# A change to a kernel

A Trainium2 kernel in raw Bass. Each change is traced through the code before it is run; then its result is given, and at the end why.

## The inputs

The reference program's inputs, by name, type and shape:

~~~text
x: float32 [4, 512, 256]
ctx_768: float32 [4, 512, 192]
L0_xattn_Wq: float32 [256, 1024]
L0_xattn_Wk: float32 [192, 1024]
L0_xattn_Wv: float32 [192, 1024]
L0_xattn_Wo: float32 [1024, 256]
L0_xattn_bo: float32 [256]
L0_xattn_q_down: float32 [256, 32]
L0_xattn_q_up: float32 [32, 1024]
L0_xattn_q_alpha: float32 [1]
L0_xattn_k_down: float32 [192, 32]
L0_xattn_k_up: float32 [32, 1024]
L0_xattn_k_alpha: float32 [1]
L0_xattn_v_down: float32 [192, 32]
L0_xattn_v_up: float32 [32, 1024]
L0_xattn_v_alpha: float32 [1]
L0_xattn_o_down: float32 [1024, 32]
L0_xattn_o_up: float32 [32, 256]
L0_xattn_o_alpha: float32 [1]
L0_xattn_Wk_ipa: float32 [192, 1024]
L0_xattn_Wv_ipa: float32 [192, 1024]
L0_ffn_wg1: float32 [256, 64]
L0_ffn_bg1: float32 [64]
L0_ffn_wg2: float32 [64, 8]
L0_ffn_w_in: float32 [8, 256, 512]
L0_ffn_w_out: float32 [8, 512, 256]
L1_xattn_Wq: float32 [256, 512]
L1_xattn_Wk: float32 [192, 512]
L1_xattn_Wv: float32 [192, 512]
L1_xattn_Wout: float32 [512, 256]
L1_xattn_bout: float32 [256]
L1_ffn_w_gate: float32 [1024, 256]
L1_ffn_w_up: float32 [1024, 256]
L1_ffn_w_down: float32 [256, 1024]
~~~

## The kernel

This version passes the check below. Parts that the changes do not touch are left out, as marked.

~~~python
from contextlib import ExitStack
import concourse.bass as bass
from concourse import mybir
F32 = mybir.dt.float32
FR = mybir.dt.float32r
BF16 = mybir.dt.bfloat16
F16 = mybir.dt.float16
I32 = mybir.dt.int32
U32 = mybir.dt.uint32
ALU = mybir.AluOpType
ACT = mybir.ActivationFunctionType
AX = mybir.AxisListType
P = 128
BANK = 512
B, N, D = 4, 512, 256
C = 192
CR = C // 2
QT = N // P
TILES = B * QT
KC = D // P
DH = 64
RANK = 32
EPS = 1e-5
# ... lines 24 to 29 left out
    def __init__(self, sem, per=1, by=None):
        self.sem, self.per, self.by = sem, per, by
# ... lines 32 to 34 left out
    for s in signals:
        if s.by == by:
            eng.sem_inc(s.sem, 1)
class Turn:
    def __init__(self, sem, base):
        self.sem, self.base = sem, base
def turn_of(stats, group, nc, name, total):
    made = stats["turns"].setdefault(group, {})
    if name not in made:
        made[name] = [stats["scope"].enter_context(nc.semaphore(f"{group}_{name}")), 0]
    turn = Turn(made[name][0], made[name][1])
    made[name][1] += total
    return turn
class Chain:
    def __init__(self, eng, sem, start=0):
        self.eng, self.sem, self.n = eng, sem, start
    def link(self, ins, by=0):
        self.n += 1
        ins.then_inc(self.sem, 1)
        self.eng.wait_ge(self.sem, self.n)
def bcast(ap, n):
    p, a = ap.shape
    return ap.rearrange("p (a o) -> p a o", o=1).broadcast_to([p, a, n])
def pool_copy(pool, out, in_, one):
    p, m, n = in_.shape
# ... lines 60 to 68 stand in the diff
    def place(self):
        def sb(name, shape, dt):
            return self.room.enter_context(self.nc.sbuf_tensor(f"{self.tag}_{name}", shape, dt, side="right"))
# ... lines 72 to 78 stand in the diff
            return self.stats["scope"].enter_context(self.nc.semaphore(f"{self.tag}_{name}"))
        self.loaded = [turn_of(self.stats, "attn", self.nc, f"w_{n}_loaded", 16) for n in "qkv"]
        self.sums_ready, self.scale, self.rounded, self.ready = (sem(f"w_{n}") for n in ("sums_ready", "scale", "rounded", "ready"))
        self.chain = sem("w_chain")
# ... lines 83 to 105 stand in the diff
    def round(self, a):
        a.wait_ge(self.scale, 1)
        for k in range(3):
            a.activation(self.raw[k][:, :], self.raw[k][:, :], ACT.Copy, bias=self.MAGIC,
                         scale=self.wr[:, k:k + 1]).then_inc(self.rounded, 1)
    def bound(self, v, k):
        v.wait_ge(self.rounded, k + 1)
        self.ch.link(v.tensor_scalar(self.raw[k][:, :], self.raw[k][:, :], self.MAGIC + 1.0, self.MAGIC - 1.0, ALU.min, ALU.max))
    def write(self, v, k):
        v.tensor_scalar(self.W[k][:, :], self.raw[k][:, :], self.MAGIC, None, ALU.subtract).then_inc(self.ready, 1)
def attention(nc, tag, X, ident, identh, stats, w, ctx_t, heads, ipa, scratch, x_in=None, routed=None, ffn=None):
    HD = heads * DH
    PAIRS = heads // 2
    OC = HD // P
    HALVES = HD // BANK
    U = PAIRS * QT
    G = B * U
    KEYS = N - IPA if ipa else N
    HIPA = heads * IPA
    RING, PRING, PTS, SLOTS, VBANKS = 3, 8, 4, 2, 4
# ... lines 126 to 132 stand in the diff
        at.setdefault(step, []).append((kind, b, k))
    for b in range(B):
        s0 = b * U
        for c in range(1, PAIRS):
            plan(s0 + 4 * c - 4, "q", b, c)
            plan(s0 + 4 * c - 2, "k", b, c)
        if ipa:
            for kt, u in enumerate((5, 7, 17, 19)):
                plan(s0 + u, "v", b, 2 * kt + 1)
            if b + 1 < B:
                for kt, u in enumerate((21, 23, 33, 35)):
                    plan(s0 + u, "v", b + 1, 2 * kt)
            plan(s0 + U + 3, "i", b, 0)
        if b + 1 < B:
            plan(s0 + U - 7, "x", b + 1, 0)
            plan(s0 + U - 5, "x", b + 1, 1)
            plan(s0 + U - 4, "q", b + 1, 0)
            plan(s0 + U - 2, "k", b + 1, 0)
        for half in range(HALVES):
            t0 = s0 + 16 * half + 22
            for qt in range(QT):
                plan(t0 + 2 * qt, "o", b, half * QT + qt)
                plan(t0 + 2 * qt + 3, "y", b, half * QT + qt)
    v_jobs = [("v", 0, 2 * kt) for kt in range(QT)] if ipa else [("v", b, kt) for b in range(B - 1) for kt in range(QT)]
    first = [("x", 0, 0), ("x", 0, 1), ("q", 0, 0), ("k", 0, 0)]
# ... lines 158 to 164 stand in the diff
    NV = len(v_jobs) + len(first)
    outs = [u for u in jobs if u[0] == "o"]
    OUT = {u: n for n, u in enumerate(outs)}
    ctx = ExitStack()
    with ctx:
        def sb(name, shape, dt, within=ctx):
            return within.enter_context(nc.sbuf_tensor(f"{tag}_{name}", shape, dt))
        def sem(name, total):
            return turn_of(stats, "attn", nc, name, total)
        def ipa_sem(name):
            return sem(name, 0) if ipa else None
        def wait(eng, s, n):
            eng.wait_ge(s.sem, s.base + n)
        ps = ctx.enter_context(nc.psum_tensor(f"{tag}_ps", [P, 8, BANK], F32))
        S_BANK, O_BANK, PJ_BANK = 0, 4, 6
        PARTS = (("h", F16), ("l", BF16))
        WQ = [sb(f"WQ{s}", [P, 2, HD], dt) for s, dt in PARTS]
        WO = [sb(f"WO{s}", [P, OC, D], dt) for s, dt in PARTS]
        WK = [sb(f"WK{s}", [P, 2, HD], dt) for s, dt in PARTS]
        bias = sb("bias", [P, D], F32)
        XT = [sb(f"XT{s}", [P, KC, N], dt) for s, dt in PARTS]
        CT = [sb(f"CT{k}", [P, 3, N], F16) for k in range(2 if ipa else B)]
        Q = sb("Q", [P, SLOTS, 2, N], F16)
        K = sb("K", [P, SLOTS, 2, N], F16)
# ... lines 189 to 211 left out
        raw = [words[:, s * 2048:s * 2048 + 2 * HD] for s in range(2)]
# ... lines 213 to 233 left out
        w_loaded = [sem(f"w_{n}_loaded", 32 if ipa and n == "o" else 16) for n in WNAMES]
# ... lines 235 to 244 left out
        up_loaded = [ipa_sem(f"up_{n}_loaded") for n in WNAMES]
# ... lines 246 to 264 left out
        pt_loaded = [sem(f"pt_loaded{k}", 16 * TURNS * G // PTS) for k in range(PTS)]
# ... lines 266 to 269 left out
        pj_free = sem("pj_free", len(jobs))
        s_filled = sem("s_filled", G)
        max_ready = sem("max_ready", G)
        p_ready = sem("p_ready", 2 * G)
        pl_ready = sem("pl_ready", 2 * G)
        pv_done = sem("pv_done", G)
        o_rz = sem("o_rz", G // 2)
        o_ready = sem("o_ready", G // 2)
# ... lines 278 to 285 left out
        if ffn:
            ffn.signals()
        ln_links = ctx.enter_context(nc.semaphore(f"{tag}_ln_links"))
        def bank_of(u):
            n = JOB[u]
# ... lines 291 to 293 left out
        def _(sp):
            def weight(name):
                k = WNAMES.index(name)
                if k >= 2 and not (ipa and name == "o"):
                    wait(sp, w_split, k - 1)
                if ipa and name == "o":
                    wait(sp, up_split, 2)
                    for i in range(2):
                        sp.dma_start(late[i].rearrange("p (c n) -> p c n", n=D), w[name][:, 4 * i:4 * i + 4, :]).then_inc(w_loaded[k].sem, 16)
                    return
                sp.dma_start(raw[k % 2].rearrange("p (c n) -> p c n", n=w[name].shape[2]), w[name]).then_inc(w_loaded[k].sem, 16)
            def load_craw(b):
                if b == 1:
                    wait(sp, pj_filled, JOB["x", 0, 1] + 1)
# ... lines 308 to 319 left out
            def load_up(name):
                k = WNAMES.index(name)
                sp.dma_start(up_raw[name], w["up"][name]).then_inc(up_loaded[k].sem, 16)
            if ipa:
                sp.dma_start(down_raw[:, 0:256], w["down"][:, 0:256]).then_inc(down_loaded[0].sem, 16)
                load_up("v")
                sp.dma_start(alpha[:, :], w["alpha"]).then_inc(alpha_loaded.sem, 16)
                weight("v")
                sp.dma_start(ci, w["ipa_ctx"]).then_inc(ipa_loaded.sem, 16)
                sp.dma_start(WI, w["k_ipa"]).then_inc(ipa_loaded.sem, 16)
                load_craw(0)
                load_up("q")
                sp.dma_start(down_raw[:, 256:1792], w["down"][:, 256:1792]).then_inc(down_loaded[1].sem, 16)
                load_up("k")
                load_up("o")
                sp.dma_start(WJ, w["v_ipa"]).then_inc(ipa_v_loaded.sem, 16)
                weight("q")
                sp.dma_start(X[:, 0:QT, :], x_in[:, 0:QT, :]).then_inc(x_loaded.sem, 16)
                weight("k")
                weight("o")
                sp.dma_start(X[:, QT:TILES, :], x_in[:, QT:TILES, :]).then_inc(x_rest.sem, 16)
                sp.dma_start(bias[:, :], w["bias"]).then_inc(bias_loaded.sem, 16)
                store_ct(0)
                load_craw(1)
                wait(sp, vwo_copied, 1)
                sp.dma_start(scratch["vwo"], VWOT.rearrange("p (c n) -> p c n", n=D)).then_inc(vwo_stored.sem, 16)
                wait(sp, vwo_stored, 16)
                load_vwo(0)
            else:
                weight("v")
# ... lines 350 to 355 stand in the diff
                weight("q")
                load_ct(2)
                load_ct(3)
                weight("o")
                sp.dma_start(bias[:, :], w["bias"]).then_inc(bias_loaded.sem, 16)
                wait(sp, mixed, 2)
                load_parts(1)
            for n in range(G):
                b, u = n // U, n % U
                if ipa and n == 0:
                    wait(sp, w_split, 4)
                if n >= PTS:
                    wait(sp, pv_done, n - PTS + 1)
                each = 2 // TURNS
                for h in range(0, 2, each):
                    e = (2 * n + h) % PRING
                    wait(sp, pl_ready, 2 * n + h + each)
                    sp.dma_start_transpose(out=PT[n % PTS][:, h:h + each, :, :].rearrange("p h k n -> p (h k) n"),
                                           in_=PHL[:, e:e + each, :, :].rearrange("p r s n -> p (r s n)")).then_inc(pt_loaded[n % PTS].sem, 16)
                if ipa and u == 29 and b + 2 < B:
                    wait(sp, pj_filled, JOB["x", b + 1, 1] + 1)
                    wait(sp, ct_stored[b], 16)
# ... lines 378 to 385 stand in the diff
                if ipa and u == 18 and b:
                    wait(sp, pj_filled, JOB["y", b - 1, 2 * QT - 1] + 1)
                    load_vwo(b)
        @block.gpsimd
        def _(pool):
            for k in range(len(VH)):
                last = pool.memset(VH[k][:, :, :, DH:DH + 1], 1.0)
            last.then_inc(cleared.sem, 1)
            def lower(name):
                k = WNAMES.index(name)
                hi, lo = split_of[name]
                wait(pool, w_hi, k + 1)
                if ipa and name == "o":
                    for i in range(2):
                        c = slice(4 * i, 4 * i + 4)
                        last = pool.tensor_tensor(lo[:, c, :].rearrange("p c n -> p (c n)"), late[i],
                                                  hi[:, c, :].rearrange("p c n -> p (c n)"), ALU.subtract)
                    last.then_inc(w_split.sem, 1)
                    return
                pool.tensor_tensor(lo[:, :, :].rearrange("p c n -> p (c n)"), raw[k % 2],
                                   hi[:, :, :].rearrange("p c n -> p (c n)"), ALU.subtract).then_inc(w_split.sem, 1)
            def split_ct(b):
                t = CT[b % 2][:, :, :]
                wait(pool, ct_hi, b + 1)
# ... lines 410 to 423 left out
            for n in range(G):
# ... lines 425 to 432 left out
                if u == 8:
                    wait(pool, bias_loaded, 16)
                    wait(pool, xn_ready, b + 1)
                    xb = X[:, b * QT:(b + 1) * QT, :]
# ... lines 437 to 439 left out
        def _(pe):
            mm = pe.matmul
            def lora(name):
                k = WNAMES.index(name)
# ... lines 444 to 459 left out
            def bank(u):
                n = JOB[u]
                ahead = VBANKS if n < NV else 2
                if n >= ahead:
                    wait(pe, pj_free, n - ahead + 1)
# ... lines 465 to 484 left out
            def project_q(b, c):
                if c == 0:
                    wait(pe, pj_free, JOB["x", b, 1] + 1)
# ... lines 488 to 515 left out
            def project_y(b, k):
                half, qt = k // QT, k % QT
                wait(pe, pj_free, JOB["o", b, k] + 1)
# ... lines 519 to 529 left out
            RUN = {"v": project_v, "x": turn_x, "q": project_q, "k": project_k, "o": turn_out, "y": project_y,
                   "i": lambda b, k: turn_image(b),
                   "s": lambda b, k: ffn.sums(pe, bank(("s", b, k))).then_inc(pj_filled.sem, 1)}
            def scores(n):
                c, qt = n // QT, n % QT
                if qt == 0:
                    wait(pe, pj_free, JOB["k", n // U, c % PAIRS] + 1)
                if n >= 2:
                    wait(pe, p_ready, 2 * (n - 1))
                for m, (i, j) in enumerate(((0, 0), (0, 1), (1, 0))):
                    for h in range(2):
                        r = slice(h * DH, (h + 1) * DH)
# ... lines 542 to 544 left out
            def weigh(n):
# ... lines 546 to 549 left out
                if ipa and n % 16 == 0:
                    wait(pe, pj_free, JOB["v", b, 2 * (QT - 1) + n // 16 % 2] + 1)
                vh, vl = VH[b % len(VH)], VL[b % len(VH)]
                for h in range(2):
                    m = (2 * (n % 2) + h) * (DH + 1)
                    o = ps[:, O_BANK + n // 2 % 2, m:m + DH + 1]
                    for kt in range(QT):
                        r = slice(0, P - (N - KEYS) if kt == QT - 1 else P)
# ... lines 558 to 562 left out
            def image_kv(j, W, ready):
                wait(pe, (ipa_loaded, ipa_v_loaded)[j], 32 - 16 * j)
                for c in range(OC):
                    for kc in range(2):
                        last = mm(ps[:, 6 + j, c * B * IPA:(c + 1) * B * IPA], W[:, kc, c * P:(c + 1) * P], ci[:, kc, :],
# ... lines 568 to 611 left out
            for g in range(G + TAIL):
                if ipa and g == 1:
                    wait(pe, vwo_copied, 1)
                if g < G:
# ... lines 616 to 620 left out
                if LAG <= g < G + LAG:
                    weigh(g - LAG)
        @block.scalar
        def _(a):
            def copy(out, in_, scale=1.0):
                return a.activation(out, in_, ACT.Copy, scale=scale)
            def w_high(name):
                k = WNAMES.index(name)
                if ipa:
                    wait(a, w_ready, k + 1)
                else:
                    wait(a, w_loaded[k], 16)
# ... lines 633 to 638 left out
                copy(hi[:, :, :].rearrange("p c n -> p (c n)"), raw[k % 2]).then_inc(w_hi.sem, 1)
# ... lines 640 to 642 left out
            def up_high(name):
                k = WNAMES.index(name)
                wait(a, up_loaded[k], 16)
                copy(US[name], up_raw[name]).then_inc(up_hi.sem, 1)
            def filled(u):
                wait(a, pj_filled, JOB[u] + 1)
                return ps[:, bank_of(u), :]
            def high(u):
# ... lines 651 to 666 left out
                if kind == "o":
                    n = OUT[u]
                    if n >= 2:
                        kind2, b2, k2 = outs[n - 2]
                        wait(a, pj_filled, JOB["y", b2, k2] + 1)
# ... lines 672 to 688 left out
                copy(DS[:, 0:256], down_raw[:, 0:256]).then_inc(down_hi.sem, 1)
                up_high("v")
                wait(a, alpha_loaded, 16)
                copy(alr[:, :], alpha[:, :], 1.0 / RANK).then_inc(alpha_ready.sem, 1)
                w_high("v")
                ct_high(0)
                up_high("q")
                wait(a, down_loaded[1], 16)
                copy(DS[:, 256:1792], down_raw[:, 256:1792]).then_inc(down_hi.sem, 1)
                up_high("k")
                up_high("o")
                w_high("q")
                for u in v_jobs:
                    high(u)
                w_high("k")
                high(first[0])
                high(first[1])
                high(first[2])
                w_high("o")
                high(first[3])
                wait(a, vwo_filled, 1)
                copy(VWOT, ps[0:B * 2 * IPA, 2:6, :].rearrange("p a n -> p (a n)")).then_inc(vwo_copied.sem, 1)
            else:
                w_high("v")
# ... lines 713 to 718 stand in the diff
                for u in v_jobs[6:]:
                    high(u)
                high(first[0])
                high(first[1])
                w_high("o")
                for u in first[2:]:
                    high(u)
            for g in range(G + TAIL):
                if 1 <= g <= G:
                    weights(g - 1)
                for u in at.get(g, []):
                    if u[0] in HI_KINDS:
                        high(u)
                if ipa and g % U == 1 and g > U:
                    b = g // U - 1
                    wait(a, ipa_sub, b + 1)
                    a.activation(SI2[:, b % 2, 0:QT * heads, :], SI2[:, b % 2, 0:QT * heads, :], ACT.Exp).then_inc(ipa_exp.sem, 1)
                if ipa and g % U == 4 and g // U + 1 < B:
                    ct_high(g // U + 1)
                if ffn and g == G + 1:
                    ffn.round(a)
        @block.vector
        def _(v):
            def hi_done(u):
                wait(v, pj_hi, HI[u] + 1)
                return ps[:, bank_of(u), :]
            def merge(name):
                k = WNAMES.index(name)
                wait(v, w_loaded[k], 32 if name == "o" else 16)
# ... lines 748 to 754 left out
                v.scalar_tensor_tensor(out=raw[k % 2], in0=ps[:, 0:4, :].rearrange("p a n -> p (a n)"),
                                       scalar=alr[:, MERGE[name]:MERGE[name] + 1], in1=raw[k % 2], op0=ALU.mult,
                                       op1=ALU.add).then_inc(w_ready.sem, 1)
            def up_low(name):
                k = WNAMES.index(name)
                wait(v, up_hi, k + 1)
                r = slice(RANK, 2 * RANK)
                v.tensor_tensor(US[name][r, :], up_raw[name][r, :], US[name][r, :].bitcast(F32), ALU.subtract).then_inc(up_split.sem, 1)
            def down_low(k, cols):
                wait(v, down_hi, k + 1)
                r = slice(2 * RANK, 3 * RANK)
                v.tensor_tensor(DS[r, cols], down_raw[r, cols], DS[r, cols].bitcast(F32), ALU.subtract).then_inc(down_split.sem, 1)
            def lower(name):
                k = WNAMES.index(name)
                hi, lo = split_of[name]
                wait(v, w_hi, k + 1)
                v.tensor_tensor(lo[:, :, :].rearrange("p c n -> p (c n)"), raw[k % 2],
                                hi[:, :, :].rearrange("p c n -> p (c n)"), ALU.subtract).then_inc(w_split.sem, 1)
            def normalise_x(b):
                if ipa and b:
                    wait(v, ct_split, 2 * b + 2)
                for t in range(QT):
                    n = b * QT + t
                    last = v.tensor_scalar(xn[:, t, :], X[:, n, :], stats["mv"][:, n, 0:1], stats["rstd"][:, n:n + 1],
                                           ALU.subtract, ALU.mult)
                last.then_inc(xn_ready.sem, 1)
            def low(u):
                kind, b, k = u
                if kind == "v":
# ... lines 784 to 786 left out
                    v.tensor_tensor(VL[i][:, kt, half * m:(half + 1) * m, :], hi_done(u).rearrange("p (h d) -> p h d", d=DH),
                                    VH[i][:, kt, half * m:(half + 1) * m, 0:DH], ALU.subtract).then_inc(pj_free.sem, 1)
                if kind == "x":
                    v.tensor_tensor(XT[1][:, k, :], hi_done(u), XT[0][:, k, :], ALU.subtract).then_inc(pj_free.sem, 1)
                if kind in "qk":
                    c = b * PAIRS + k
                    T, scale = (Q, SCALE) if kind == "q" else (K, 1.0)
                    v.scalar_tensor_tensor(out=T[:, c % SLOTS, 1, :], in0=hi_done(u), scalar=scale,
                                           in1=T[:, c % SLOTS, 0, :], op0=ALU.mult,
                                           op1=ALU.subtract).then_inc(pj_free.sem, 1)
                if kind == "o":
                    v.tensor_tensor(OT[1][:, k % 2, :, :].rearrange("p c n -> p (c n)"), hi_done(u),
                                    OT[0][:, k % 2, :, :].rearrange("p c n -> p (c n)"),
                                    ALU.subtract).then_inc(pj_free.sem, 1)
                if kind == "y":
                    wait(v, pj_filled, JOB[u] + 1)
                    wait(v, bias_added, b + 1)
                    xt = X[:, b * QT + k % QT, :]
                    v.tensor_tensor(xt, ps[:, bank_of(u), 0:D], xt, ALU.add).then_inc(pj_free.sem, 1)
                if kind == "s":
                    wait(v, pj_filled, JOB[u] + 1)
                    ffn.scales(v, ps[:, bank_of(u), :]).then_inc(pj_free.sem, 1)
                if kind == "i":
                    wait(v, pj_filled, JOB[u] + 1)
                    v.tensor_copy(PIT[:, :], ps[0:DH, bank_of(u), :]).then_inc(pj_free.sem, 1)
            def normalise(j):
# ... lines 813 to 817 left out
                if group >= 2:
                    b2, half = (group - 2) // HALVES, (group - 2) % HALVES
                    wait(v, pj_filled, JOB["o", b2, half * QT + QT - 1] + 1)
# ... lines 821 to 826 left out
            def mix(b, first, last):
                for i in range(first, last):
# ... lines 829 to 834 left out
                    add = v.scalar_tensor_tensor(out=X[:, n, :], in0=yc[:, c, t, :], scalar=stats["gate"][:, c, n:n + 1],
                                                 in1=X[:, n, :], op0=ALU.mult, op1=ALU.add)
                    if t == QT - 1:
                        add.then_inc(mixed.sem, 1)
            def normal(t0, t1, part):
                spare = [stats[k][:, t0:t1] for k in ("ve", "sd", "tmp")] if ipa else [a[:, t0:t1] for a in lt]
                one, two, half_v = spare
                y, tiles = stats["rstd"][:, t0:t1], range(t0, t1)
                if part == 0 and not ipa:
                    wait(v, mixed, t1 // QT * 2)
                if part == 0:
                    for t in tiles:
                        last = v.bn_stats(stats["st"][:, t, :], X[:, t, :])
                    ln.link(last)
                if part == 1:
                    for t in tiles:
                        last = v.bn_aggr(stats["mv"][:, t, :], stats["st"][:, t, :])
                    ln.link(last)
                    ln.link(v.tensor_scalar(one, stats["mv"][:, t0:t1, 1], EPS, None, ALU.add))
                    v.tensor_scalar(half_v, one, -0.5, None, ALU.mult)
                    ln.link(v.tensor_scalar(two.bitcast(I32), one.bitcast(I32), 1, None, ALU.logical_shift_right))
                    ln.link(v.tensor_scalar(y.bitcast(I32), two.bitcast(I32), -1.0, float(0x5F3759DF), ALU.mult, ALU.add))
                if part == 2:
                    for _ in range(3):
                        ln.link(v.tensor_tensor(two, y, y, ALU.mult))
                        ln.link(v.tensor_tensor(one, two, half_v, ALU.mult))
                        ln.link(v.scalar_tensor_tensor(out=y, in0=one, scalar=1.5, in1=y, op0=ALU.add, op1=ALU.mult))
            ln = Chain(v, ln_links)
            if ipa:
                v.memset(VB[:, :, :, :, :], 0.0).then_inc(cleared.sem, 1)
                down_low(0, slice(0, 256))
# ... lines 866 to 869 left out
                v.tensor_tensor(WV[1][:, :, :].rearrange("p c n -> p (c n)"), raw[0],
                                WV[0][:, :, :].rearrange("p c n -> p (c n)"), ALU.subtract).then_inc(w_split.sem, 1)
                up_low("q")
                down_low(1, slice(256, 1792))
# ... lines 874 to 876 left out
                wait(v, ipa_kvc, 1)
                v.tensor_tensor(KI[:, :, :, 1, :], image, KI[:, :, :, 0, :], ALU.subtract).then_inc(ipa_kvc.sem, 1)
                up_low("k")
                up_low("o")
                merge("q")
                wait(v, x_loaded, 16)
                normal(0, QT, 0)
                normal(0, QT, 1)
                lower("q")
                wait(v, ipa_kv, 1)
                wait(v, cleared, 1)
                for h in range(2):
                    r = slice(h * DH, (h + 1) * DH)
                    last = v.tensor_copy(VB[r, :, :, h, :], ps[r, 7, 0:OC * B * IPA].rearrange("p (c b t) -> p c b t", b=B, t=IPA))
                last.then_inc(ipa_kvc.sem, 1)
                normal(0, QT, 2)
                normalise_x(0)
                merge("k")
                for u in v_jobs:
                    low(u)
                lower("k")
                low(first[0])
                low(first[1])
                merge("o")
# ... lines 901 to 906 stand in the diff
                    mix(0, 2 * k, 2 * k + 2)
                    low(v_jobs[2 + k])
                for part in range(3):
                    normal(0, QT, part)
                    low(v_jobs[6 + part])
                normalise_x(0)
                for u in v_jobs[9:] + first:
                    low(u)
            for g in range(G + TAIL + 1):
                for u in at.get(g - 1, []):
                    low(u)
                if g < G:
                    wait(v, s_filled, g + 1)
                    if ipa:
                        i = g % QT * heads + 2 * (g // QT % PAIRS)
                        v.tensor_copy(SI2[:, g // U % 2, i:i + 2, :], ps[:, S_BANK + 2 * (g % 2):S_BANK + 2 * (g % 2) + 2, KEYS:N])
                    v.tensor_reduce(nm[:, g % 4, :], ps[:, S_BANK + 2 * (g % 2):S_BANK + 2 * (g % 2) + 2, 0:KEYS], AX.X,
                                    ALU.max, negate=True).then_inc(max_ready.sem, 1)
                    nb = g // U + 1
                    if ipa and nb < B and g % U in (10, 12, 14):
                        if g == 10:
                            wait(v, x_rest, 16)
                        normal(nb * QT, (nb + 1) * QT, (g % U - 10) // 2)
                    if not ipa:
                        u, half = g % U, g % U // 8
                        if g < 4:
                            mix(1, 2 * g, 2 * g + 2)
                        if half and nb + 1 < B:
                            mix(nb + 1, u - 8, u - 7)
                        if nb < B and u in (4, 5, 6):
                            normal(nb * QT, (nb + 1) * QT, u - 4)
                    if g % U == U - 9 and nb < B:
                        normalise_x(nb)
                if ipa and G <= g < G + B - 1:
                    t0 = (g - G) * QT
                    if g == G:
                        wait(v, pj_free, JOB["y", B - 2, 2 * QT - 1] + 1)
# ... lines 944 to 963 stand in the diff
                    v.tensor_reduce(mi[:, :], o, AX.X, ALU.max).then_inc(ipa_max.sem, 1)
                    wait(v, ipa_max, g // U)
                    v.tensor_tensor(o, o, bcast(mi[:, :], IPA), ALU.subtract).then_inc(ipa_sub.sem, 1)
                if ipa and g % U == 2 and g > U:
                    b = g // U - 1
                    o = SI2[:, b % 2, 0:QT * heads, :]
                    wait(v, ipa_exp, b + 1)
                    v.tensor_reduce(mi[:, :], o, AX.X, ALU.add).then_inc(ipa_sum.sem, 1)
                    wait(v, ipa_sum, 2 * b + 1)
                    v.reciprocal(mi[:, :], mi[:, :]).then_inc(ipa_sum.sem, 1)
                    wait(v, ipa_sum, 2 * b + 2)
                    v.tensor_tensor(o, o, bcast(mi[:, :], IPA), ALU.mult).then_inc(ipa_p.sem, 1)
def mixture(nc, tag, X, identh, stats, w, routed):
    E, H, G = 8, 512, 64
    HC = H // P
    NT = 2 * TILES + E - 1
    RING, AHEAD, XRING, HRING, IN_BANKS = 4, 4, 4, 3, 3
    X_LEAD, OUT_LAG, BACK_LAG = 2, 3, 4
    RAWS, PAIRS, SETS = 8, TILES // 2, 4
    MAGIC = 1.5 * 2 ** 23
    ctx = ExitStack()
    with ctx:
        def sb(name, shape, dt):
            return ctx.enter_context(nc.sbuf_tensor(f"{tag}_{name}", shape, dt))
        def sem(name):
            return ctx.enter_context(nc.semaphore(f"{tag}_{name}"))
# ... lines 990 to 996 left out
        raw = sb("raw", [P, RAWS, KC * H], F32)
# ... lines 998 to 1000 left out
        wg1 = sb("wg1", [P, KC, G], F32)
        WG = [sb(f"WG{s}", [P, KC, P], dt) for s, dt in (("h", F16), ("l", BF16))]
        wg2 = sb("wg2", [G, E], F32)
        bg1 = sb("bg1", [G, 1], F32)
        GT = sb("GT", [G, 2, H], F32)
        L = sb("L", [P, TILES, E], F32)
        best = sb("best", [P, TILES, E], F32)
        which = sb("which", [P, TILES, E], U32)
# ... lines 1009 to 1015 left out
        ones = sb("ones", [P, P], BF16)
        before = sb("before", [P, P], BF16)
# ... lines 1018 to 1026 left out
        base = sb("base", [P, E], F32)
# ... lines 1028 to 1052 left out
        PARTS = [(both_w[k % 2][0], PAIR * (k // 2) + j) for k in range(2 * E // PAIR) for j in range(PAIR)]
# ... lines 1054 to 1058 left out
        w_loaded = [sem(f"w_loaded{k}") for k in range(SETS)]
# ... lines 1060 to 1096 left out
        def _(sp):
# ... lines 1098 to 1100 left out
            def load_w(k):
                (W, name), e = LOADS[k]
# ... lines 1103 to 1108 left out
                sp.dma_start(raw[:, j:j + PAIR, :].rearrange("p e (c n) -> p e c n", n=w[name].shape[3]),
                             w[name][e:e + PAIR].rearrange("e p c n -> p e c n")).then_inc(w_loaded[k % SETS], 16)
# ... lines 1111 to 1143 left out
        def _(pool):
# ... lines 1145 to 1147 left out
            pool.iota(experts[:, :, :], [[0, TILES], [1, E]], base=0, channel_multiplier=0,
                      allow_small_or_imprecise_dtypes=True)
            pool.iota(lane[:, :], [[1, P]], base=0, channel_multiplier=0, allow_small_or_imprecise_dtypes=True)
            pool.iota(turn[:, :, :], [[1, NT], [0, E]], base=0, channel_multiplier=0,
                      allow_small_or_imprecise_dtypes=True)
            pool.iota(token[:, 0, :], [[P, TILES]], base=1, channel_multiplier=1, allow_small_or_imprecise_dtypes=True)
            pool.iota(token[:, 1, :], [[-P, TILES]], base=-1, channel_multiplier=-1, allow_small_or_imprecise_dtypes=True)
            pool.iota(spare[:, :], [[P, NT]], base=2 * TILES * P + 1, channel_multiplier=1,
                      allow_small_or_imprecise_dtypes=True)
            pool.memset(ones[:, :], 1.0)
# ... lines 1158 to 1160 left out
            pool.affine_select(out=upto[:, :, :], in_=upto[:, :, :], compare_op=ALU.is_ge, fill=0.0, base=0,
                               pattern=[[1, E], [-1, E]], channel_multiplier=0)
            pool.affine_select(out=beforef[:, :], in_=beforef[:, :], compare_op=ALU.is_gt, fill=0.0, base=0,
# ... lines 1164 to 1167 left out
            for k in BY_POOL:
                W, e = PARTS[k]
                pool.wait_ge(w_hi, k + 1)
                pool.tensor_tensor(W[1][:, e, :, :].rearrange("p c n -> p (c n)"), raw[:, k % RAWS, :],
                                   W[0][:, e, :, :].rearrange("p c n -> p (c n)"), ALU.subtract).then_inc(w_split, 1)
# ... lines 1173 to 1194 left out
        def _(pe):
# ... lines 1196 to 1232 left out
            for d in range(1, TILES):
                mm(ps[:, 6, d * E:TILES * E], ones[:, :], both[:, 0:TILES - d, :].rearrange("p t e -> p (t e)"),
                   start=False, stop=(d == TILES - 1))
            for t in range(TILES):
                last = mm(ps[:, 7, 0:E], ones[:, :], both[:, t, :], start=(t == 0), stop=(t == TILES - 1))
# ... lines 1238 to 1289 left out
        def _(a):
            def w_high(first, last):
                for k in range(first, last):
                    W, e = PARTS[k]
                    a.wait_ge(w_loaded[k // PAIR % SETS], 16 * (k // PAIR // SETS + 1))
                    a.activation(W[0][:, e, :, :].rearrange("p c n -> p (c n)"), raw[:, k % RAWS, :], ACT.Copy).then_inc(w_hi, 1)
# ... lines 1296 to 1298 left out
            def gate_gelu(b):
# ... lines 1300 to 1302 left out
                a.activation(GT[:, b % 2, :], ps[0:G, Z_BANK + b % 2, :], ACT.Gelu, bias=bg1[:, :]).then_inc(g_ready, 1)
# ... lines 1304 to 1339 left out
        def _(v):
# ... lines 1341 to 1343 left out
            def normalised(p):
                for t in (2 * p, 2 * p + 1):
                    last = v.tensor_scalar(xn[:, t, :], X[:, t, :], stats["mv"][:, t, 0:1], stats["rstd"][:, t:t + 1],
# ... lines 1347 to 1364 left out
            def w_low(first, last):
                for k in range(first, last):
                    if k in BY_POOL:
                        continue
                    W, e = PARTS[k]
                    v.wait_ge(w_hi, k + 1)
                    v.tensor_tensor(W[1][:, e, :, :].rearrange("p c n -> p (c n)"), raw[:, k % RAWS, :],
                                    W[0][:, e, :, :].rearrange("p c n -> p (c n)"), ALU.subtract).then_inc(w_split_v, 1)
# ... lines 1373 to 1375 left out
            for t in last_rows:
                last = v.bn_stats(stats["st"][:, t, :], X[:, t, :])
# ... lines 1378 to 1383 left out
            ch.link(v.tensor_scalar(one, stats["mv"][:, (B - 1) * QT:TILES, 1], EPS, None, ALU.add))
# ... lines 1385 to 1390 left out
            ch.link(v.tensor_copy(WG[0][:, :, 0:G], wg1[:, :, :]))
            v.tensor_tensor(WG[1][:, :, 0:G], wg1[:, :, :], WG[0][:, :, 0:G], ALU.subtract).then_inc(wg_split, 1)
# ... lines 1393 to 1429 left out
            ch.link(v.tensor_reduce(last_t[:, :], cnt_e[:, :, :], AX.X, ALU.add))
            ch.link(v.tensor_tensor(base[:, :], last_t[:, :], cnt[:, :], ALU.subtract))
            ch.link(v.tensor_scalar(base[:, :], base[:, :], float(P), None, ALU.mult))
            ch.link(v.tensor_tensor(slot[:, :, :], ps[:, 6, 0:TILES * E].rearrange("p (t e) -> p t e", e=E),
                                    base[:, :].rearrange("p (o e) -> p o e", o=1).broadcast_to([P, TILES, E]), ALU.add))
            v.tensor_tensor(tmp[:, 0, :, :], mask[:, 0, :, :], slot[:, :, :], ALU.mult)
            ch.link(v.tensor_tensor(tmp[:, 1, :, :], mask[:, 1, :, :], slot[:, :, :], ALU.mult))
            ch.link(v.tensor_reduce(place[:, :], tmp[:, :, :, :].rearrange("p c t e -> p (c t) e"), AX.X, ALU.add))
# ... lines 1438 to 1441 left out
            for c in range(2):
                k = slice(c * TILES, (c + 1) * TILES)
# ... lines 1444 to 1450 left out
            ch.link(v.tensor_reduce(etabf[:, :], passed[:, :, :], AX.X, ALU.add))
# ... lines 1452 to 1463 left out
            def gates():
                v.wait_ge(l_exp, 1)
                v.tensor_reduce(den[:, :], L[:, :, :], AX.X, ALU.add)
                ch.link(v.tensor_tensor(tmp[:, 0, :, :], mask[:, 1, :, :], L[:, :, :], ALU.mult))
                v.tensor_reduce(gate[:, 1, :], tmp[:, 0, :, :], AX.X, ALU.add)
# ... lines 1469 to 1496 left out
def bit_ffn(nc, tag, X, stats, w, out):
    H = 1024
# ... lines 1499 to 1501 left out
    COUNT = float(H * D)
# ... lines 1503 to 1508 left out
    with ctx:
        def sb(name, shape, dt):
            return ctx.enter_context(nc.sbuf_tensor(f"{tag}_{name}", shape, dt))
        def sem(name):
            return ctx.enter_context(nc.semaphore(f"{tag}_{name}"))
        pg = ctx.enter_context(nc.psum_tensor(f"{tag}_pg", [P, GU, 2, BANK], F32))
        py = ctx.enter_context(nc.psum_tensor(f"{tag}_py", [P, 2, BANK], F32))
        WG, WU, WD = (a[:, :].rearrange("p (c n) -> p c n", n=n) for a, n in zip(w.W, (H, H, D)))
        ws = w.ws
# ... lines 1518 to 1550 left out
        def _(sp):
# ... lines 1552 to 1561 left out
            def store(t):
                sp.wait_ge(x_added, t + 1)
                sp.dma_start(out[:, t, :], X[:, t, :]).then_inc(stored, 16)
# ... lines 1565 to 1575 left out
        def _(pe):
            mm = pe.matmul
            def gate_up(t, half):
# ... lines 1579 to 1583 left out
                for j, W in enumerate((WG, WU)):
                    for kc in range(KC):
                        last = mm(pg[:, u % GU, j, :], xqT[:, t % XQ, kc, :], W[:, kc, half * BANK:(half + 1) * BANK],
# ... lines 1587 to 1603 left out
        def _(pool):
            def normalise(first, last):
                for t in range(first, last):
                    pool.tensor_scalar(xn[:, t, :], X[:, t, :], nmean[:, t:t + 1], stats["rstd"][:, t:t + 1],
# ... lines 1608 to 1614 left out
            def h_weigh(t):
                pool.wait_ge(h_scale, t + 1)
                pool.tensor_scalar(hm[:, 3, t:t + 1], hm[:, 2, t:t + 1], ws[:, 2:3], None, ALU.mult).then_inc(h_weight, 1)
# ... lines 1618 to 1668 left out
        def _(v):
# ... lines 1670 to 1673 left out
            def last_group():
                tiles = slice(NT - GRP, NT)
                one, two, half_v = (stats[k][:, tiles] for k in ("ve", "sd", "tmp"))
                y = stats["rstd"][:, tiles]
                for t in range(NT - GRP, NT):
                    last = v.bn_stats(stats["st"][:, t, :], X[:, t, :])
                xc.link(last)
                for t in range(NT - GRP, NT):
                    last = v.bn_aggr(stats["mv"][:, t, :], stats["st"][:, t, :])
                xc.link(last)
                xc.link(v.tensor_scalar(one, stats["mv"][:, tiles, 1], EPS, None, ALU.add))
                v.tensor_scalar(half_v, one, -0.5, None, ALU.mult)
                xc.link(v.tensor_scalar(two.bitcast(I32), one.bitcast(I32), 1, None, ALU.logical_shift_right))
                xc.link(v.tensor_scalar(y.bitcast(I32), two.bitcast(I32), -1.0, float(0x5F3759DF), ALU.mult, ALU.add))
                for _ in range(3):
                    xc.link(v.tensor_tensor(two, y, y, ALU.mult))
                    xc.link(v.tensor_tensor(one, two, half_v, ALU.mult))
                    xc.link(v.scalar_tensor_tensor(out=y, in0=one, scalar=1.5, in1=y, op0=ALU.add, op1=ALU.mult))
                mean(NT - GRP, NT)
            def x_max(g):
                tiles = slice(g * GRP, (g + 1) * GRP)
                v.wait_ge(xn_ready, (g + 1) * GRP)
                xc.link(v.tensor_reduce(xm[:, 0, tiles], xn[:, tiles, :], AX.X, ALU.max, apply_absolute_value=True))
                xc.link(v.tensor_scalar(xm[:, 0, tiles], xm[:, 0, tiles], EPS, None, ALU.max))
                xc.link(v.reciprocal(xm[:, 1, tiles], xm[:, 0, tiles]))
                v.tensor_scalar(xm[:, 1, tiles], xm[:, 1, tiles], QMAX, None, ALU.mult).then_inc(x_scale, 1)
            def x_weights(g):
                tiles = slice(g * GRP, (g + 1) * GRP)
                for k in range(2):
# ... lines 1703 to 1709 stand in the diff
            last_group()
            x_max(1)
            x_weights(1)
            def gate(t, half):
                u = 2 * t + half
                v.wait_ge(silu_ready, u + 1)
                if t >= HB:
                    v.wait_ge(h_rounded, t - HB + 1)
                v.scalar_tensor_tensor(out=h[:, t % HB, half, :], in0=pg[:, u % GU, 1, :], scalar=xm[:, 3, t:t + 1],
                                       in1=sg[:, u % GU, :], op0=ALU.mult, op1=ALU.mult).then_inc(h_ready, 1)
            def h_max(t):
                v.wait_ge(h_ready, 2 * t + 2)
                one = slice(t, t + 1)
                ch.link(v.tensor_reduce(hm[:, 0, one], h[:, t % HB, :, :], AX.XY, ALU.max, apply_absolute_value=True))
                ch.link(v.tensor_scalar(hm[:, 2, one], hm[:, 0, one], EPS, 1.0 / QMAX, ALU.max, ALU.mult))
                v.reciprocal(hm[:, 1, one], hm[:, 2, one]).then_inc(h_scale, 1)
            def add(t):
                v.wait_ge(y_filled, t + 1)
                v.wait_ge(h_weight, t + 1)
                v.scalar_tensor_tensor(out=X[:, t, :], in0=py[:, t % 2, 0:D], scalar=hm[:, 3, t:t + 1], in1=X[:, t, :],
                                       op0=ALU.mult, op1=ALU.add).then_inc(x_added, 1)
            for s in range(NT + LAG + 1):
                if s > LAG:
                    add(s - LAG - 1)
# ... lines 1734 to 1740 left out
def network(nc, a, out):
    with ExitStack() as ctx:
        def sb(name, shape, dt):
            return ctx.enter_context(nc.sbuf_tensor(name, shape, dt))
        X = sb("X", [P, TILES, D], F32)
        ident = sb("ident", [P, P], F32)
        identh = sb("identh", [P, P], F16)
        stats = {
            "st": sb("ln_st", [P, TILES, 6], F32), "mv": sb("ln_mv", [P, TILES, 2], F32),
            "ve": sb("ln_ve", [P, TILES], F32), "rstd": sb("ln_rstd", [P, TILES], F32), "gate": sb("gate", [P, 2, TILES], F32),
            "one": sb("one", [P, 1], F32),
        }
# ... lines 1753 to 1756 left out
        with nc.Block() as block:
            @block.gpsimd
            def _(pool):
# ... lines 1760 to 1762 left out
                pool.affine_select(out=ident[:, :], in_=ident[:, :], compare_op=ALU.not_equal, fill=1.0, base=0,
# ... lines 1764 to 1769 left out
        def spare(name, shape, dt):
            return [nc.dram_tensor(f"{name}{b}", shape, dt).ap() for b in range(B)]
# ... lines 1772 to 1776 left out
        attention(nc, "A", X, ident, identh, stats, {
# ... lines 1778 to 1783 left out
        mixture(nc, "M", X, identh, stats, {
# ... lines 1785 to 1788 left out
        ternary = TernaryWeights(nc, "W", stats, {
            "gate": chunks(a["gateT"], P), "up": chunks(a["upT"], P), "down": chunks(a["downwT"], P),
        })
        with ternary.room:
            ternary.place()
            attention(nc, "C", X, ident, identh, stats, {
                "q": chunks(a["L1_xattn_Wq"], P), "k": chunks(a["wk1"], P), "v": chunks(a["wv1"], P),
                "o": chunks(a["L1_xattn_Wout"], P), "bias": a["bout"],
            }, ctx_t, heads=8, ipa=False, scratch=scratch, routed=routed, ffn=ternary)
            bit_ffn(nc, "F", X, stats, ternary, out.rearrange(tiles, p=P))
def kernel(**inputs):
# ... lines 1800 to 1826 left out
    for name, v in a.items():
        v = np.ascontiguousarray(v)
        arrays[f"in_{name}"] = v
        aps[name] = nc.dram_tensor(f"in_{name}", v.shape, mb.dt.from_np(v.dtype), kind="ExternalInput").ap()
# ... lines 1831 to 1834 left out
~~~

## The check

Each version is built for the chip and then run in the instruction-level simulator with its race detector on. The run must end, and the outputs must be finite and agree with the reference within bounds. A version can fail by a data race, a semaphore race, a deadlock, NaN or inf, wrong values, a read of memory that it has not written, or a refusal by the build. The simulator fills memory that was never written with NaN and refuses most reads of bytes that still belong to an earlier tile.

## Change 1, to the kernel above

~~~diff
--- before.py
+++ after.py
@@ -60,9 +60,7 @@
     return pool.tensor_tensor(out, in_, one[0:p, :].rearrange("p (a o) -> p a o", o=1).broadcast_to([p, m, n]), ALU.mult)
 class TernaryWeights:
     COUNT, QMAX, MAGIC = float(D * 1024), 127.0, 1.5 * 2 ** 23
-    LOAD_AT = {24: 0, 28: 1, 32: 2}
-    SUM_AT = (40, 42, 44, 46, 50, 52)
-    SCALE_AT = 55
+    SCALE_AT = 3
     def __init__(self, nc, tag, stats, w):
         self.nc, self.tag, self.stats, self.w = nc, tag, stats, w
         self.room = ExitStack()
@@ -72,7 +70,7 @@
         H = 1024
         self.raw = [sb(f"raw{k}", [P, 2 * H], F32) for k in range(3)]
         self.W = [sb(f"W{n}", [P, 2 * H], BF16) for n in "GUD"]
-        self.ones, self.wsum = sb("ones", [P, P], F32), sb("wsum", [P, 8], F32)
+        self.ones, self.wsum = sb("ones", [P, P], F32), sb("wsum", [P, 4], F32)
         self.ws, self.wr = sb("ws", [P, 4], F32), sb("wr", [P, 4], F32)
     def signals(self):
         def sem(name):
@@ -83,23 +81,20 @@
     def load(self, sp, k):
         src = self.w[("gate", "up", "down")[k]]
         sp.dma_start(self.raw[k][:, :].rearrange("p (c n) -> p c n", n=src.shape[2]), src).then_inc(self.loaded[k].sem, 16)
-    def part_sum(self, v, i):
-        k, n = i // 2, slice(i % 2 * 1024, (i % 2 + 1) * 1024)
-        if i == 0:
-            v.memset(self.ones[:, :], 1.0)
-            v.memset(self.wsum[:, 6:8], 0.0)
-        if i % 2 == 0:
-            v.wait_ge(self.loaded[k].sem, self.loaded[k].base + 16)
-        last = v.tensor_reduce(self.wsum[:, i:i + 1], self.raw[k][:, n], AX.X, ALU.add, apply_absolute_value=True)
-        if i == 5:
-            last.then_inc(self.sums_ready, 1)
+    def clear(self, v):
+        v.memset(self.ones[:, :], 1.0)
+        v.memset(self.wsum[:, 3:4], 0.0).then_inc(self.sums_ready, 1)
+    def magnitudes(self, a):
+        for k in range(3):
+            a.wait_ge(self.loaded[k].sem, self.loaded[k].base + 16)
+            last = a.activation(self.W[k][:, :], self.raw[k][:, :], ACT.Abs, accum_out=self.wsum[:, k:k + 1])
+        last.then_inc(self.sums_ready, 1)
     def sums(self, pe, o):
-        pe.wait_ge(self.sums_ready, 1)
-        return pe.matmul(o[:, 0:8], self.ones[:, :], self.wsum[:, :], start=True, stop=True)
+        pe.wait_ge(self.sums_ready, 2)
+        return pe.matmul(o[:, 0:4], self.ones[:, :], self.wsum[:, :], start=True, stop=True)
     def scales(self, v, o):
         self.ch = Chain(v, self.chain)
-        self.ch.link(v.tensor_reduce(self.ws[:, :], o[:, 0:8].rearrange("p (k i) -> p k i", i=2), AX.X, ALU.add))
-        self.ch.link(v.tensor_scalar(self.ws[:, :], self.ws[:, :], 1.0 / self.COUNT, EPS, ALU.mult, ALU.max))
+        self.ch.link(v.tensor_scalar(self.ws[:, :], o[:, 0:4], 1.0 / self.COUNT, EPS, ALU.mult, ALU.max))
         v.reciprocal(self.wr[:, :], self.ws[:, :]).then_inc(self.scale, 1)
         v.wait_ge(self.scale, 1)
         return v.tensor_scalar(self.ws[:, 0:2], self.ws[:, 0:2], 1.0 / self.QMAX, None, ALU.mult)
@@ -126,7 +121,6 @@
     LAG = 4
     TURNS = 2 if ipa else 1
     TAIL = 13 + LAG
-    STATS_AT = (54, 60, G + 1)
     WNAMES = "vqko" if ipa else "vkqo"
     at = {}
     def plan(step, kind, b, k):
@@ -158,7 +152,7 @@
     if not ipa:
         first = first[:2] + [("v", B - 1, 0), ("v", B - 1, 1)] + first[2:] + [("v", B - 1, 2), ("v", B - 1, 3)]
     if ffn:
-        plan(ffn.SCALE_AT, "s", B - 1, 0)
+        plan(ffn.SCALE_AT, "s", 0, 0)
     jobs = v_jobs + first + [u for s in sorted(at) for u in at[s]]
     JOB = {u: n for n, u in enumerate(jobs)}
     HI = {u: n for n, u in enumerate([u for u in jobs if u[0] not in "iys"])}
@@ -350,6 +344,8 @@
                 load_ct(0)
                 weight("k")
                 load_ct(1)
+                for k in range(3):
+                    ffn.load(sp, k)
                 for s, n in routed["stored"]:
                     sp.wait_ge(s, n)
                 load_parts(0)
@@ -378,8 +374,6 @@
                     load_craw(b + 2)
                 if ipa and u == 12 and b + 1 < B:
                     store_ct(b + 1)
-                if ffn and n in ffn.LOAD_AT:
-                    ffn.load(sp, ffn.LOAD_AT[n])
                 if not ipa and u == 4 and b + 2 < B:
                     wait(sp, mixed, 2 * (b + 2))
                     load_parts(b + 2)
@@ -713,6 +707,7 @@
                 w_high("k")
                 for u in v_jobs[:6]:
                     high(u)
+                ffn.magnitudes(a)
                 for s, n in routed["stored"]:
                     a.wait_ge(s, n)
                 w_high("q")
@@ -901,6 +896,7 @@
                 low(first[2])
                 low(first[3])
             else:
+                ffn.clear(v)
                 for u in v_jobs[:2]:
                     low(u)
                 for k in range(4):
@@ -944,20 +940,21 @@
                     normal(t0, t0 + QT, 0)
                 if ipa and G + B - 1 <= g < G + B + 1:
                     normal(0, TILES - QT, g - G - B + 2)
-                if ffn and g in STATS_AT:
-                    done = STATS_AT.index(g)
-                    wait(v, pj_free, JOB["y", done, QT - 1] + 1)
-                    normal(done * QT, (done + 1) * QT, 0)
+                for done in range(B - 1):
+                    if ffn and g == G + 1:
+                        wait(v, pj_free, JOB["y", done, QT - 1] + 1)
+                        normal(done * QT, (done + 1) * QT, 0)
                 if ffn and G + 2 <= g < G + 4:
                     normal(0, TILES - QT, g - G - 1)
+                if ffn and g == G + 4:
+                    ffn.bound(v, 0)
+                    ffn.write(v, 0)
                 if LAG < g < G + LAG + 2 and (g - LAG) % 2 == 0:
                     normalise((g - LAG) // 2 - 1)
-                if ffn and g in ffn.SUM_AT:
-                    ffn.part_sum(v, ffn.SUM_AT.index(g))
-                if ffn and g in (G + 5, G + 10):
-                    ffn.bound(v, (g - G) // 5 - 1)
                 if ffn and g in (G + 8, G + 12):
-                    ffn.write(v, (g - G) // 4 - 2)
+                    ffn.bound(v, (g - G) // 4 - 1)
+                if ffn and g == G + 10:
+                    ffn.write(v, 1)
                 if ipa and g % U == 0 and g:
                     o = SI2[:, (g // U - 1) % 2, 0:QT * heads, :]
                     wait(v, max_ready, g)
@@ -1703,7 +1700,6 @@
                     last = v.tensor_scalar(xm[:, 2 + k, tiles], xm[:, 0, tiles], ws[:, k:k + 1], None, ALU.mult)
                 xc.link(last)
             mean(0, NT - GRP)
-            w.bound(v, 2)
             w.write(v, 2)
             x_max(0)
             x_weights(0)
~~~

### Trace

1. Hunks in order.
   - Constants: `LOAD_AT` and `SUM_AT` go, `SCALE_AT` becomes 3.
   - `place`: `wsum` shrinks from 8 to 4 columns.
   - `part_sum` (VectorE) becomes `clear` (VectorE) and `magnitudes` (ScalarE, `accum_out`, with `W[k]` as dump). `sums_ready` is waited to 2. `scales` loses one reduction.
   - `STATS_AT` goes, and job "s" becomes `("s", 0, 0)` at step 3.
   - SP: three `ffn.load` calls move from n = 24, 28, 32 to just after `load_ct(1)`, touching `raw[0..2]` and the `loaded` semaphores.
   - ScalarE: `magnitudes` after six v jobs. VectorE: `clear` at the start.
   - VectorE tail: statistics for three batches at G+1, bounds and writes at G+4, G+8, G+10, G+12. `w.bound(v, 2)` leaves `bit_ffn`.

2. Sizes and counts. C has heads=8, so PAIRS=4, QT=4, U=16, G=64, LAG=4, TAIL=17. The Vector loop runs g = 0..81, so G+12 = 76 is reached. `wsum` shrinks, so no space question arises.

3. `sums_ready`. `clear` gives one on its last memset and `magnitudes` gives one on its last ACTIVATE. `pe.wait_ge(self.sums_ready, 2)` needs the total of both, so neither alone can meet it. The first two ACTIVATEs carry no increment, but the PSUM page of the Trainium skill states that the ScalarE queue is strict FIFO, and the increment is on the last. Columns 0..2 come from `accum_out` and column 3 from the memset, so all four columns that the matmul reads have a writer.

4. Job "s" at step 3. For b=0 the q plans fall on 0, 4, 8 and the k plans on 2, 6, 10, so step 3 holds "s" alone. PE runs it at g=3 and VectorE's `low` takes it at g=4 through `at.get(g - 1, [])`. `JOB` is built from the same list, and "s" is excluded from `HI`. `o[:, 0:4]` is written by PE and read after `pj_filled`. Column 3 sums to 0 and is raised to EPS, so the reciprocal is finite.

5. Tail. `round` on ScalarE at g=65 waits `scale`, produced at VectorE g=4. `bound(0)` and `write(0)` come at 68; `bound` at 72 uses (72-64)//4-1 = 1 and at 76 it uses 2. `write(1)` at 74 follows `bound(1)`, and `w.write(v, 2)` in `bit_ffn` follows `bound(2)`. Each `bound` waits `rounded` at k+1 and links before the write. The ACT dump into `W[k]` precedes `round` on the same FIFO, and VectorE writes `W[k]` only after `rounded`, which closes that write-after-write.

6. Statistics at G+1: three waits on `pj_free` for "y" jobs of batches 0..2. The last, `("y", 2, 3)`, is planned at t0 + 9 = 32+22+9 = 63, and its `low` comes at VectorE g=64, before 65. The waits are therefore preceded by their increments.

7. The early loads. Which semaphores do they raise? `self.loaded = [turn_of(self.stats, "attn", self.nc, f"w_{n}_loaded", 16) for n in "qkv"]`. Attention makes `w_loaded = [sem(f"w_{n}_loaded", ...) for n in WNAMES]`, and its `sem` is `turn_of(stats, "attn", nc, name, total)`. Group and names are identical, so `turn_of` returns the same hardware semaphore with a later base. `ffn.signals()` comes after `w_loaded`. With c the base of attention C, the weight load is meant to give c+16 and the ternary load c+32. The separation rests on turns: the ternary increments must not start before the attention waits have passed.

8. In the old order, `ffn.load` ran at n = 24, 28 and 32, each after `wait(sp, pv_done, n - PTS + 1)`; at n=24 that is 21. Those weighings use V, and the scores before them use Q and K, so the v, k and q weights had long been waited for. The new order on SP is: `weight("v")`, `load_ct(0)`, `weight("k")`, `load_ct(1)`, then `ffn.load(0)` on `w_q_loaded`, `ffn.load(1)` on `w_k_loaded`, `ffn.load(2)` on `w_v_loaded`. `weight` waits only for k >= 2, so v and k issue freely. The body of `load_ct` is left out; no printed line there waits for the weights.

9. Case q. Only 16 increments exist for `w_q_loaded` until `weight("q")` issues. `magnitudes` waits c+32 for k=0, so it needs both loads. Is that a deadlock? `weight("q")` waits `w_split` 1, which follows `w_high("v")`, issued on ScalarE before `magnitudes`; the `routed["stored"]` waits do not depend on ScalarE here. No printed cycle exists. `w_high("q")` then waits c+16 behind an already passed c+32, so its data is in place, though its intended increment has changed owner.

10. Case k. `weight("k")` is to bring `w_k_loaded` from c to c+16, and ScalarE's `w_high("k")` does `wait(a, w_loaded[k], 16)`. `ffn.load(1)` raises the same semaphore by 16 with no SP wait printed in between. Can its increments count toward c+16 before the weight has landed? The DMA page says a DMA's engines each post +1 independently, that completion is not FIFO per issuing engine, and that two DMAs in flight on one semaphore can pass a wait before the first has fully landed. For example, ten engines of `weight("k")` and six of `ffn.load(1)` reach c+16. `copy(hi..., raw[1])` then reads part of `raw[1]` before it is written.

11. Case v is the same: `w_high("v")` waits c+16 on `w_v_loaded`, raised by `weight("v")` and by `ffn.load(2)`. SP does not wait for ScalarE to pass that wait before issuing `ffn.load(2)`; the `routed["stored"]` waits come only after the three loads. Both waits can be met by different increments.

12. Another risk: the loads, the memsets and the `W[k]` dump now precede the `routed["stored"]` waits, so they could touch mixture buffers still being stored. The mixture's store sources and their addresses are left out, so this remains undecided.

13. Weighing. The arithmetic, the "s" move and the tail close. The fault met first is the sharing of `w_v_loaded` and `w_k_loaded` between weight loads and ternary loads in flight together. Stale weight reads follow from it, but the ambiguous wait is the root. The forecast is a semaphore race; the remaining doubt is whether unseen lines in `load_ct` order the loads.

Verdict before the run: it fails with a semaphore race (chance of passing: 10 in 100).

### Result

The version failed with a semaphore race.

~~~text
SemaphoreRace: Activation (I-17560) waits for semaphore $102 attn_w_v_loaded >= 32, which can be met by SP (I-14281) (incremented it to 32) and also by SP (I-14287) (incremented it to 48): on hardware the wait may pass after either.
~~~

## Trying a fix

Step 11 found it: Activation's `attn_w_v_loaded >= 32` is `w_high("v")`, I-14281 is likely `weight("v")`, and I-14287, reaching 48, likely `ffn.load(2)`. Steps 9 and 10 give the q and k twins. SP must issue all three ternary loads after those waits; `w_hi` at 3 proves them passed.

~~~diff
--- before.py
+++ after.py
@@ -345,6 +345,4 @@
                 weight("k")
                 load_ct(1)
-                for k in range(3):
-                    ffn.load(sp, k)
                 for s, n in routed["stored"]:
                     sp.wait_ge(s, n)
@@ -357,4 +355,7 @@
                 wait(sp, mixed, 2)
                 load_parts(1)
+                wait(sp, w_hi, 3)
+                for k in range(3):
+                    ffn.load(sp, k)
             for n in range(G):
                 b, u = n // U, n % U
@@ -708,8 +709,8 @@
                 for u in v_jobs[:6]:
                     high(u)
-                ffn.magnitudes(a)
                 for s, n in routed["stored"]:
                     a.wait_ge(s, n)
                 w_high("q")
+                ffn.magnitudes(a)
                 for u in v_jobs[6:]:
                     high(u)
@@ -897,5 +898,4 @@
                 low(first[3])
             else:
-                ffn.clear(v)
                 for u in v_jobs[:2]:
                     low(u)
@@ -907,4 +907,5 @@
                     low(v_jobs[6 + part])
                 normalise_x(0)
+                ffn.clear(v)
                 for u in v_jobs[9:] + first:
                     low(u)
~~~

The third `w_hi` increment follows ScalarE's v, k and q waits, so the ternary increments come after all three. `magnitudes` moves behind `w_high("q")`, otherwise it would wait for loads that wait for it. The loads now follow the `routed["stored"]` waits, and `clear` follows `mix(0, ...)`, which likely settles step 12. SP's `mixed` wait needs only earlier v jobs, so no printed cycle appears. A fault in left-out lines remains possible. Chance of passing: 80 in 100.

The patched version passed the check.

The run confirms that the patch cures the race, though not on a chip, where the patched version was not run. It adds more order than the reported race needs: the loads also follow the `mixed` wait and `load_parts(1)`. "SP must" is too strict: separate semaphores for the ternary loads, or a wait on SP for the weight loads' own increments, would also remove the race. The q case is no twin of k: in change 1 `w_high("q")` stood behind the c+32 wait in `magnitudes`, so its data was in place. "Only earlier v jobs" omits `mix(0, ...)`, which raises `mixed`. The run does not show that `clear` had to move; that rests on left-out lines.

## Why change 1 failed

The rule on the DMA page of the Trainium skill decides: with two DMAs in flight on one semaphore, early engine completions of the second can fill the count before the first has fully landed. On a chip, by that page, `copy(hi...)` could read `raw[0]` too soon; no chip run is shown. Before the change, SP's `pv_done` waits protected these lines: attention's weight waits had already passed.

The trace in hindsight. The trace's forecast was right. Step 7 decided it by showing that the names are identical; step 11 followed it to the pair that fits the counts 32 and 48 in the message. Step 7's "must not start before the attention waits have passed" is too strict: ternary increments ordered after the weight load's own increments are safe too.

The deciding numbers hold on recounting: the old load at n = 24 waited for 24 - 4 + 1 = 21, and C's turn starts at 16 after A's.

Step 10's k race is a second instance that the message does not reach; the patched version orders it too. Steps 9 and 10 rested on left-out lines, step 10 on those of `load_ct`; the message settles that nothing there orders the v pair. Step 12's doubt about mixture stores stays undecided, because the patched version issues the loads after the `routed["stored"]` waits.

To carry over. When a DMA is moved earlier, find every other DMA that raises the same semaphore, including through a shared group and name, and check that its increments are ordered after each earlier wait that does not count them, or after the increments which that wait counts.
